# A change to a kernel

A Trainium2 kernel in Tile for eight cores. Each change is traced through the code before it is run; then its result is given, and at the end why.

## The inputs

From the reference program:

~~~python
kernel_name = 'mk_xattn_seq_d1_seqx_r4_61881b'
~~~

The reference program's inputs, by name, type and shape, before any split over the cores:

~~~text
x: bfloat16 [8, 512, 320]
ctx_2048: bfloat16 [8, 1601, 512]
fside_Bx4x4_0: bfloat16 [8, 4, 4]
L0_xattn_w_q: bfloat16 [320, 320]
L0_xattn_w_k: bfloat16 [512, 320]
L0_xattn_w_v: bfloat16 [512, 320]
L0_xattn_w_k_ip: bfloat16 [512, 320]
L0_xattn_w_v_ip: bfloat16 [512, 320]
L0_xattn_w_out: bfloat16 [320, 320]
L0_xattn_b_out: bfloat16 [320]
~~~

## The kernel

This version passes the check below. Lines that stand in the diff are not repeated here, as marked.

~~~python
# ... lines 1 to 4 stand in the diff
from concourse.libnrt import get_dma_mask_from_physical, logical_to_physical_core_id
from concourse.libnrt import PhysicalAddress
BF = mybir.dt.bfloat16
F32 = mybir.dt.float32
ALU = mybir.AluOpType
ACTF = mybir.ActivationFunctionType
AX = mybir.AxisListType
H, DH, D, C = 20, 16, 320, 512
# ... lines 13 to 19 stand in the diff
        "x": (ax, None, None),
        "ctx_2048": (ax, None, None),
        "fside_Bx4x4_0": (ax, None, None),
# ... lines 23 to 35 stand in the diff
    x, ctx, bbox = ins["x"], ins["ctx_2048"], ins["fside_Bx4x4_0"]
    wq, wk, wv = ins["L0_xattn_w_q"], ins["L0_xattn_w_k"], ins["L0_xattn_w_v"]
    wki, wvi = ins["L0_xattn_w_k_ip"], ins["L0_xattn_w_v_ip"]
    wo, bo = ins["L0_xattn_w_out"], ins["L0_xattn_b_out"]
# ... lines 40 to 55 stand in the diff
        wk_s = pool.tile([128, 4, 384], BF, name="wk_s")
        wv_s = pool.tile([128, 4, D], BF, name="wv_s")
# ... lines 58 to 135 stand in the diff
                pv = ps_p.tile([128, D], F32, name="pv", tag="pp")
                for c in range(4):
# ... lines 138 to 203 stand in the diff
                V.tensor_scalar(out=bx[:, :, 1:4:2], in0=bx[:, :, 1:4:2], scalar1=15.0, scalar2=None, op0=ALU.mult)
                inx = wpool.tile([128, 4], F32, name="inx")
                tmp = wpool.tile([128, 4], F32, name="tmp4")
                V.tensor_scalar(out=inx[:], in0=bx[:, :, 0], scalar1=cst[:, 12:13], scalar2=None, op0=ALU.is_le)
                V.tensor_scalar(out=tmp[:], in0=bx[:, :, 2], scalar1=cst[:, 12:13], scalar2=None, op0=ALU.is_ge)
                V.tensor_tensor(out=inx[:], in0=inx[:], in1=tmp[:], op=ALU.mult)
                iny = wpool.tile([128, 4, 4], F32, name="iny")
                tm2 = wpool.tile([128, 4, 4], F32, name="tm2")
                yb = cst[:, 13:17].unsqueeze(2).broadcast_to([128, 4, 4])
                V.tensor_tensor(out=iny[:], in0=yb, in1=bx[:, :, 1].unsqueeze(1).broadcast_to([128, 4, 4]), op=ALU.is_ge)
# ... lines 214 to 341 stand in the diff
~~~

## The check

Each version is built for the chip and then run in the instruction-level simulator with its race detector on. The run must end, and the outputs must be finite and agree with the reference within bounds. A version can fail by a data race, a semaphore race, a deadlock, NaN or inf, wrong values, a read of memory that it has not written, or a refusal by the build. The simulator fills memory that was never written with NaN and refuses most reads of bytes that still belong to an earlier tile. Tile gives a tile its slot at its first write; tiles of one tag take their slots in the order in which the code first writes them, while other ready work may be reordered; a deadlock over slots is found when the kernel is built. The race detector takes semaphore waits and drains, with what follows from them, as order. Queue order serves between TensorE's matmuls and transposes, except in the row-tile case below; on another engine it does not order a compute instruction's write after an earlier compute instruction's read, whatever the distance. It also counts as data races, when nothing orders them, two engines on one PSUM bank and 32-partition quadrant, reads included; two matmuls from different row tiles of one tiling mode into one bank and quadrant; and two Pool instructions in which different Q7 cores both read or both write the same 16 partitions, the cores being counted from each operand's start partition. A wait on an engine's compute instruction covers its earlier compute instructions. Most reads of SBUF or PSUM bytes last written under another tensor's name are refused, padding included.

## Change 1, to the kernel above

~~~diff
--- before.py
+++ after.py
@@ -1,4 +1,5 @@
 import numpy as np
+import ml_dtypes
 import concourse.bass as bass
 import concourse.tile as tile
 from concourse import mybir
@@ -13,7 +14,9 @@
 NQ, NK, NIP = 512, 1593, 8
 NT = 12
 KPAD = 1664
-VW_ = 17
+SHIFT = -20.0
+TRI = [128, 128, 64]
+STAGES = [[0, 1], [2, 3], [4, 5, 6, 7], [8, 9, 10, 11]]
 def input_shard_spec():
     ax = ("core_a", "core_b", "hbm")
     return {
@@ -23,13 +26,13 @@
     }
 def _constants():
     p = np.arange(128)
-    c = np.zeros((128, 160), np.float32)
+    c = np.zeros((128, 32), np.float32)
     c[:, 0:4] = ((p[:, None] % 64) // 16 == np.arange(4)).astype(np.float32)
     c[:, 4:12] = (p[:, None] // 16 == np.arange(8)).astype(np.float32)
     c[:, 12] = p % 32
     c[:, 13:17] = p[:, None] // 32 + 4 * np.arange(4)
-    c[:, 17] = (p % 64 < 57).astype(np.float32)
-    c[:, 32:160] = np.eye(128)
+    c[:, 17] = (p < 57).astype(np.float32)
+    c[:, 18] = ((p >= 64) & (p < 121)).astype(np.float32)
     return c
 def kernel(tc, ins, outs):
     nc = tc.nc
@@ -40,16 +43,20 @@
     out = outs[0]
     V, S, P, T = nc.vector, nc.scalar, nc.gpsimd, nc.tensor
     table = nc.inline_tensor(_constants(), name="consts_tab")
+    eye = nc.inline_tensor(np.eye(128, dtype=ml_dtypes.bfloat16), name="eye_tab")
     from contextlib import ExitStack
     with ExitStack() as st:
         pool = st.enter_context(tc.tile_pool(name="keep", bufs=1))
-        ppool = st.enter_context(tc.tile_pool(name="probs", bufs=24))
+        ppa = st.enter_context(tc.tile_pool(name="probs3", bufs=12))
+        ppb = st.enter_context(tc.tile_pool(name="probs2", bufs=12))
         wpool = st.enter_context(tc.tile_pool(name="work", bufs=2))
-        ps_s = st.enter_context(tc.psum_pool(name="ps_s", bufs=2))
-        ps_p = st.enter_context(tc.psum_pool(name="ps_p", bufs=2))
-        every = pool.tile([128, 4, 8, D], BF, name="every")
-        res = pool.tile([128, 4, D], BF, name="res")
-        cst = pool.tile([128, 160], F32, name="cst")
+        ps_a = st.enter_context(tc.psum_pool(name="ps_a", bufs=1))
+        ps_b = st.enter_context(tc.psum_pool(name="ps_b", bufs=1))
+        ps_p = st.enter_context(tc.psum_pool(name="ps_p", bufs=3))
+        every = [pool.tile([128, 8, D], BF, name=f"every{q}") for q in range(4)]
+        res = [pool.tile([128, D], BF, name=f"res{q}") for q in range(4)]
+        cst = pool.tile([128, 32], F32, name="cst")
+        ident = pool.tile([128, 128], BF, name="ident")
         xs = pool.tile([128, 4, D], BF, name="xs")
         cx = pool.tile([128, 13, C], BF, name="cx")
         wq_s = pool.tile([128, 3, 384], BF, name="wq_s")
@@ -58,78 +65,98 @@
         wki_s = pool.tile([128, 4, D], BF, name="wki_s")
         wvi_s = pool.tile([128, 4, D], BF, name="wvi_s")
         wo_s = pool.tile([128, 3, D], BF, name="wo_s")
+        wo_p = pool.tile([128, 5, D], BF, name="wo_p")
         bo_s = pool.tile([128, D], BF, name="bo_s")
         bb_s = pool.tile([128, 16], BF, name="bb_s")
-        nc.sync.dma_start(out=xs[:], in_=x[0].rearrange("(t p) d -> p t d", p=128))
-        nc.scalar.dma_start(out=cx[:, 0:4, :], in_=ctx[0, 0:512, :].rearrange("(t p) c -> p t c", p=128))
+        def ctx_load(eng, a, b):
+            eng.dma_start(out=cx[:, a:b, :], in_=ctx[0, a * 128:b * 128, :].rearrange("(t p) c -> p t c", p=128))
+        nc.sync.dma_start(out=xs[:, 0, :], in_=x[0, 0:128, :])
+        ctx_load(nc.scalar, 0, 2)
+        nc.gpsimd.dma_start(out=ident[:], in_=eye[:, :])
+        nc.sync.dma_start(out=wq_s[:, 0:2, 0:D], in_=wq[0:256, :].rearrange("(t p) d -> p t d", p=128))
+        nc.scalar.dma_start(out=wk_s[:, :, 0:D], in_=wk[:, :].rearrange("(t p) d -> p t d", p=128))
+        nc.sync.dma_start(out=wq_s[0:64, 2, 0:D], in_=wq[256:320, :])
         nc.gpsimd.dma_start(out=cst[:], in_=table[:, :])
-        nc.sync.dma_start(out=wq_s[:, 0:2, 0:D], in_=wq[0:256, :].rearrange("(t p) d -> p t d", p=128))
-        nc.sync.dma_start(out=wq_s[0:64, 2, 0:D], in_=wq[256:320, :])
-        nc.sync.dma_start(out=wk_s[:, :, 0:D], in_=wk[:, :].rearrange("(t p) d -> p t d", p=128))
-        nc.gpsimd.dma_start(out=cx[:, 4:8, :], in_=ctx[0, 512:1024, :].rearrange("(t p) c -> p t c", p=128))
-        nc.gpsimd.dma_start(out=cx[:, 8:12, :], in_=ctx[0, 1024:1536, :].rearrange("(t p) c -> p t c", p=128))
-        nc.gpsimd.dma_start(out=cx[0:65, 12, :], in_=ctx[0, 1536:1601, :])
+        ctx_load(nc.sync, 2, 4)
+        ctx_load(nc.sync, 4, 8)
+        nc.sync.dma_start(out=xs[:, 1:4, :], in_=x[0, 128:512, :].rearrange("(t p) d -> p t d", p=128))
+        ctx_load(nc.sync, 8, 12)
+        nc.sync.dma_start(out=cx[0:65, 12, :], in_=ctx[0, 1536:1601, :])
         nc.sync.dma_start(out=wv_s[:], in_=wv[:, :].rearrange("(t p) d -> p t d", p=128))
-        nc.gpsimd.dma_start(out=wki_s[:], in_=wki[:, :].rearrange("(t p) d -> p t d", p=128))
-        nc.gpsimd.dma_start(out=wvi_s[:], in_=wvi[:, :].rearrange("(t p) d -> p t d", p=128))
+        nc.sync.dma_start(out=wki_s[:], in_=wki[:, :].rearrange("(t p) d -> p t d", p=128))
+        nc.sync.dma_start(out=wvi_s[:], in_=wvi[:, :].rearrange("(t p) d -> p t d", p=128))
         nc.sync.dma_start(out=wo_s[:, 0:2, :], in_=wo[0:256, :].rearrange("(t p) d -> p t d", p=128))
         nc.sync.dma_start(out=wo_s[0:64, 2, :], in_=wo[256:320, :])
-        nc.gpsimd.dma_start(out=bo_s[:], in_=bo.rearrange("(o d) -> o d", o=1).broadcast_to([128, D]))
-        nc.gpsimd.dma_start(out=bb_s[:], in_=bbox[0].rearrange("(o m) c -> o (m c)", o=1).broadcast_to([128, 16]))
-        ident = pool.tile([128, 128], BF, name="ident")
-        V.tensor_copy(out=ident[:], in_=cst[:, 32:160])
-        P.memset(every[:], 0.0)
         xT = pool.tile([128, 3, NQ], BF, name="xT")
         QT = pool.tile([128, 3, NQ], BF, name="QT")
-        QM = pool.tile([128, 4, 3, 4, 128], BF, name="QM")
+        QM = [pool.tile([128, 3, 4, 128], BF, name=f"QM{q}") for q in range(4)]
         cxT = pool.tile([128, 4, KPAD], BF, name="cxT")
         cipT = pool.tile([128, 4, NIP], BF, name="cipT")
         KT = pool.tile([128, 3, KPAD], BF, name="KT")
         KP = pool.tile([128, 2, 128], BF, name="KP")
-        VA = pool.tile([128, 13, H, VW_], BF, name="VA")
-        P.memset(cxT[:, :, 1593:1600], 0.0)
-        P.memset(cxT[:, :, 1657:1664], 0.0)
-        P.memset(KP[:], 0.0)
-        P.memset(VA[:], 1.0)
+        VA = pool.tile([128, 13, H, 32], BF, name="VA")
         xb = pool.tile([128, 4, D], F32, name="xb")
+        on2 = [pool.tile([128, 5, 4, 32], BF, name=f"on{k}") for k in range(2)]
+        warm = pool.tile([128, 1], F32, name="warm")
+        V.memset(warm[:], 0.0)
         every_out = out.rearrange("b (t p) d -> p t b d", p=128)
-        tri = [128, 128, 64]
         with tc.manual_schedule(engines={mybir.EngineType.PE, mybir.EngineType.Activation}):
+            S.activation(out=warm[:], in_=warm[:], func=ACTF.Exp)
             P.tensor_copy(out=wq_s[:, 0:2, 320:384], in_=wq_s[:, 0:2, 256:320])
             P.tensor_copy(out=wq_s[0:64, 2, 320:384], in_=wq_s[0:64, 2, 256:320])
             P.tensor_copy(out=wk_s[:, :, 320:384], in_=wk_s[:, :, 256:320])
-            for c in range(3):
-                n = tri[c]
-                pt = ps_p.tile([128, 512], BF, name="pt", tag="pp")
-                for t in range(4):
-                    T.transpose(pt[0:n, t * 128:(t + 1) * 128], xs[:, t, c * 128:c * 128 + n], ident[:])
-                V.tensor_copy(out=xT[0:n, c, :], in_=pt[0:n, :])
-            def ctx_T(t):
+            P.memset(cxT[:, :, 1593:1600], 0.0)
+            P.memset(cxT[:, :, 1657:1664], 0.0)
+            P.memset(KP[:], 0.0)
+            for t in range(13):
+                P.memset(VA[:, t, :, :], 1.0)
+            P.memset(wo_p[:], 0.0)
+            for hh in range(4):
+                P.dma_start(out=wo_p[32 * hh:32 * hh + 16, :, :],
+                            in_=wo.rearrange("(u hh d) n -> hh d u n", u=5, hh=4)[hh])
+            for k in range(2):
+                P.memset(on2[k][:], 0.0)
+            P.dma_start(out=bo_s[:], in_=bo.rearrange("(o d) -> o d", o=1).broadcast_to([128, D]))
+            P.dma_start(out=bb_s[:], in_=bbox[0].rearrange("(o m) c -> o (m c)", o=1).broadcast_to([128, 16]))
+            def x_T(t):
+                pt = ps_p.tile([128, 3, 128], BF, name="pt", tag="pp")
+                for c in range(3):
+                    T.transpose(pt[0:TRI[c], c, :], xs[:, t, c * 128:c * 128 + TRI[c]], ident[:])
+                V.tensor_copy(out=xT[:, 0:2, t * 128:(t + 1) * 128], in_=pt[:, 0:2, :])
+                V.tensor_copy(out=xT[0:64, 2, t * 128:(t + 1) * 128], in_=pt[0:64, 2, :])
+            def ctx_T(t, early=False):
                 pt = ps_p.tile([128, 4, 128], BF, name="pt", tag="pp")
                 n = 128 if t < NT else 65
                 for c in range(4):
                     T.transpose(pt[:, c, 0:n], cx[0:n, t, c * 128:(c + 1) * 128], ident[0:n, 0:n])
                 if t < NT:
-                    V.tensor_copy(out=cxT[:, :, t * 128:(t + 1) * 128], in_=pt[:])
+                    if early:
+                        S.activation(out=cxT[:, :, t * 128:(t + 1) * 128], in_=pt[:], func=ACTF.Copy)
+                    else:
+                        V.tensor_copy(out=cxT[:, :, t * 128:(t + 1) * 128], in_=pt[:])
                 else:
                     V.tensor_copy(out=cxT[:, :, 1536:1593], in_=pt[:, :, 0:57])
                     V.tensor_copy(out=cxT[:, :, 1600:1657], in_=pt[:, :, 0:57])
                     V.tensor_copy(out=cipT[:], in_=pt[:, :, 57:65])
-            def q_proj(g):
+            def q_proj(g, lo, hi):
+                n = hi - lo
                 pq = ps_p.tile([128, 512], F32, name="pq", tag="pp")
                 for c in range(3):
-                    T.matmul(pq[:], lhsT=wq_s[0:tri[c], c, g * 128:(g + 1) * 128], rhs=xT[0:tri[c], c, :], start=c == 0, stop=c == 2)
-                V.tensor_copy(out=QT[:, g, :], in_=pq[:])
+                    T.matmul(pq[:, 0:n], lhsT=wq_s[0:TRI[c], c, g * 128:(g + 1) * 128], rhs=xT[0:TRI[c], c, lo:hi], start=c == 0, stop=c == 2)
+                V.tensor_copy(out=QT[:, g, lo:hi], in_=pq[:, 0:n])
+                if lo == 0:
+                    masks(0, g)
+            def masks(qb, g):
                 for hh in range(4):
-                    V.tensor_scalar(out=QM[:, :, g, hh, :], in0=QT[:, g, :].rearrange("p (b q) -> p b q", b=4),
+                    V.tensor_scalar(out=QM[qb][:, g, hh, :], in0=QT[:, g, qb * 128:(qb + 1) * 128],
                                     scalar1=cst[:, hh:hh + 1], scalar2=None, op0=ALU.mult)
             def k_proj(s, g):
-                lo, n = (s * 512, 512) if s < 3 else (1536, 128)
+                lo, n = (STAGES[s][0] * 128, len(STAGES[s]) * 128) if s < 4 else (1536, 128)
                 pk = ps_p.tile([128, 512], F32, name="pk", tag="pp")
                 for c in range(4):
                     T.matmul(pk[:, 0:n], lhsT=wk_s[:, c, g * 128:(g + 1) * 128], rhs=cxT[:, c, lo:lo + n], start=c == 0, stop=c == 3)
                 V.tensor_copy(out=KT[:, g, lo:lo + n], in_=pk[:, 0:n])
-                if s == 3 and g < 2:
+                if s == 4 and g < 2:
                     V.tensor_copy(out=KP[0:64, g, 0:64], in_=pk[0:64, 0:64])
                     V.tensor_copy(out=KP[64:128, g, 64:128], in_=pk[64:128, 0:64])
             def v_proj(t):
@@ -138,66 +165,77 @@
                     T.matmul(pv[:], lhsT=cxT[:, c, t * 128:(t + 1) * 128], rhs=wv_s[:, c, :], start=c == 0, stop=c == 3)
                 V.tensor_copy(out=VA[:, t, :, 0:16], in_=pv[:].rearrange("p (h d) -> p h d", h=H))
                 if t == NT:
-                    V.tensor_scalar(out=VA[:, t, :, 16:17], in0=VA[:, t, :, 16:17], scalar1=cst[:, 17:18], scalar2=None, op0=ALU.mult)
-            units = []
-            for s in range(3):
-                for pair in ((0, 1), (2, 3)):
-                    for t in range(4 * s, 4 * s + 4):
-                        for u in pair:
-                            units.append(("n", u, t))
-                for t in range(4 * s, 4 * s + 4):
-                    units.append(("n", 4, t))
-            units += [("p", 0, NT), ("p", 1, NT), ("u", 4, NT)]
-            chunks = [units[i:i + 3] for i in range(0, len(units), 3)]
-            def s_mm(qb, ch):
-                ps = ps_s.tile([128, 3, 512], F32, name="sc", tag="sc")
-                for i, (kind, u, t) in enumerate(ch):
+                    for u in range(5):
+                        k = 17 + (u % 2 if u < 4 else 0)
+                        V.tensor_scalar(out=VA[:, t, 4 * u:4 * u + 4, :], in0=VA[:, t, 4 * u:4 * u + 4, :],
+                                        scalar1=cst[:, k:k + 1], scalar2=None, op0=ALU.mult)
+            def bank_list(qb):
+                r = []
+                for s in range(4):
+                    for pair in ((0, 1), (2, 3)):
+                        for t in STAGES[s]:
+                            for u in pair:
+                                r.append((qb, "n", u, t))
+                    for t in STAGES[s]:
+                        r.append((qb, "n", 4, t))
+                r += [(qb, "p", 0, NT), (qb, "p", 1, NT), (qb, "n", 4, NT)]
+                return r
+            banks = []
+            for qb in range(4):
+                banks += bank_list(qb)
+            chunks = []
+            k = 0
+            while k < len(banks):
+                n = 3 if len(chunks) % 2 == 0 else 2
+                chunks.append(banks[k:k + n])
+                k += n
+            def s_mm(ci, ch):
+                big = ci % 2 == 0
+                n = len(ch)
+                ps = (ps_a if big else ps_b).tile([128, 3 if big else 2, 512], F32, name="sc", tag="sc")
+                pr = (ppa if big else ppb).tile([128, 3 if big else 2, 512], BF, name="pr", tag="pr")
+                for i, (qb, kind, u, t) in enumerate(ch):
                     if kind == "p":
-                        T.matmul(ps[:, i, :], lhsT=KP[:, u, :], rhs=QM[:, qb, u, :, :].rearrange("p h q -> p (h q)"), start=True, stop=True)
+                        T.matmul(ps[:, i, :], lhsT=KP[:, u, :], rhs=QM[qb][:, u, :, :].rearrange("p h q -> p (h q)"), start=True, stop=True)
                     else:
                         g, r = (u // 2, 64 * (u % 2)) if u < 4 else (2, 64 * (t % 2))
                         T.matmul(ps[:, i, :], lhsT=KT[r:r + 64, g, t * 128:(t + 1) * 128],
-                                 rhs=QM[r:r + 64, qb, g, :, :].rearrange("p h q -> p (h q)"), start=True, stop=True)
-                pr = ppool.tile([128, 3, 512], BF, name="pr", tag="pr")
-                S.activation(out=pr[:], in_=ps[:], func=ACTF.Exp, scale=0.25)
+                                 rhs=QM[qb][r:r + 64, g, :, :].rearrange("p h q -> p (h q)"), start=True, stop=True)
+                S.activation(out=pr[:, 0:n, :], in_=ps[:, 0:n, :], func=ACTF.Exp, bias=SHIFT, scale=0.25)
                 return pr
             acc = {}
-            first = {}
-            def av(qb, ch, pr, last):
-                if qb not in acc:
-                    acc[qb] = [ps_p.tile([128, H, VW_], F32, name="acc", tag="pp") for _ in range(2)]
-                    first[qb] = [True, True]
-                todo = []
-                for i, (kind, u, t) in enumerate(ch):
-                    for hh in range(4):
-                        for r in range(2):
-                            if kind == "p":
-                                h = 8 * u + 4 * r + hh
-                            else:
-                                h = 4 * u + hh
-                            if kind == "u" and r == 1:
-                                continue
-                            todo.append((i, hh, r, h, t))
-                for k, (i, hh, r, h, t) in enumerate(todo):
-                    rows = slice(64 * r, 64 * r + 64)
-                    T.matmul(acc[qb][r][:, h, :], lhsT=pr[rows, i, hh * 128:(hh + 1) * 128], rhs=VA[rows, t, h, :],
-                             start=first[qb][r], stop=True, skip_group_check=True)
-                    first[qb][r] = False
+            seen = set()
+            def av(ch, pr):
+                for i, (qb, kind, u, t) in enumerate(ch):
+                    if qb not in acc:
+                        acc[qb] = (ps_p.tile([128, 4, 128], F32, name="acc", tag="pp"), ps_p.tile([128, 1, 128], F32, name="acc5", tag="pp"))
+                    for v in ((2 * u, 2 * u + 1) if kind == "p" else (u,)):
+                        for hh in range(4):
+                            a, col = (acc[qb][0], v) if v < 4 else (acc[qb][1], 0)
+                            key = (qb, v == 4, hh)
+                            T.matmul(a[32 * hh:32 * hh + 32, col, :], lhsT=VA[:, t, 4 * v + hh, :], rhs=pr[:, i, hh * 128:(hh + 1) * 128],
+                                     start=key not in seen, stop=True, skip_group_check=True)
+                            seen.add(key)
             PI = pool.tile([128, 2, NQ], BF, name="PI")
             VWo = pool.tile([128, 2, D], BF, name="VWo")
-            def ip_part():
-                bdk = wpool.tile([128, 3, 8, NIP], BF, name="bdk")
-                bdv = wpool.tile([128, 3, 8, NIP], BF, name="bdv")
+            bdk = pool.tile([128, 3, 8, NIP], BF, name="bdk")
+            bdv = pool.tile([128, 3, 8, NIP], BF, name="bdv")
+            sip = pool.tile([128, 4, H, NIP], F32, name="sip")
+            mx = pool.tile([128, 4, H], F32, name="mx")
+            pn = pool.tile([128, 4, H, NIP], BF, name="pn")
+            mk = pool.tile([128, 4, 8], F32, name="mk")
+            def ip_kv():
                 for w, bd in ((wki_s, bdk), (wvi_s, bdv)):
                     pk = ps_p.tile([128, 3, NIP], F32, name="pki", tag="pp")
                     for g in range(3):
                         for c in range(4):
-                            T.matmul(pk[0:tri[g], g, :], lhsT=w[:, c, g * 128:g * 128 + tri[g]], rhs=cipT[:, c, :],
+                            T.matmul(pk[0:TRI[g], g, :], lhsT=w[:, c, g * 128:g * 128 + TRI[g]], rhs=cipT[:, c, :],
                                      start=c == 0, stop=c == 3)
                     for g in range(3):
-                        n = tri[g]
+                        n = TRI[g]
                         V.tensor_tensor(out=bd[0:n, g, :, :], in0=pk[0:n, g, :].unsqueeze(1).broadcast_to([n, 8, NIP]),
                                         in1=cst[0:n, 4:12].unsqueeze(2).broadcast_to([n, 8, NIP]), op=ALU.mult)
+            def ip_mask():
                 bx = wpool.tile([128, 4, 4], F32, name="bx")
                 V.tensor_copy(out=bx[:], in_=bb_s[:].rearrange("p (m c) -> p m c", m=4))
                 V.tensor_scalar(out=bx[:, :, 0:3:2], in0=bx[:, :, 0:3:2], scalar1=31.0, scalar2=None, op0=ALU.mult)
@@ -214,128 +252,197 @@
                 V.tensor_tensor(out=tm2[:], in0=yb, in1=bx[:, :, 3].unsqueeze(1).broadcast_to([128, 4, 4]), op=ALU.is_le)
                 V.tensor_tensor(out=iny[:], in0=iny[:], in1=tm2[:], op=ALU.mult)
                 V.tensor_tensor(out=iny[:], in0=iny[:], in1=inx[:].unsqueeze(1).broadcast_to([128, 4, 4]), op=ALU.mult)
-                mk = wpool.tile([128, 4, 8], F32, name="mk")
                 anyb = wpool.tile([128, 4], F32, name="anyb")
                 V.tensor_reduce(out=anyb[:], in_=iny[:], axis=AX.X, op=ALU.max)
                 V.tensor_scalar(out=mk[:, :, 0:4], in0=anyb[:].unsqueeze(2).broadcast_to([128, 4, 4]), scalar1=-10000.0, scalar2=None, op0=ALU.mult)
                 V.tensor_scalar(out=mk[:, :, 4:8], in0=iny[:], scalar1=10000.0, scalar2=-10000.0, op0=ALU.mult, op1=ALU.add)
-                sip = wpool.tile([128, 4, H, NIP], F32, name="sip")
-                for qb in range(4):
-                    pi = ps_p.tile([128, H, NIP], F32, name="pi", tag="pp")
-                    for g in range(3):
-                        n = tri[g]
-                        T.matmul(pi[:, 8 * g:8 * g + n // 16, :].rearrange("p h j -> p (h j)"), lhsT=QT[0:n, g, qb * 128:(qb + 1) * 128],
-                                 rhs=bdk[0:n, g, 0:n // 16, :].rearrange("p h j -> p (h j)"), start=True, stop=True)
-                    V.scalar_tensor_tensor(out=sip[:, qb, :, :], in0=pi[:], scalar=0.25,
-                                           in1=mk[:, qb, :].unsqueeze(1).broadcast_to([128, H, NIP]), op0=ALU.mult, op1=ALU.add)
-                mx = wpool.tile([128, 4, H], F32, name="mx")
+            def ip_score(qb):
+                pi = ps_p.tile([128, H, NIP], F32, name="pi", tag="pp")
+                for g in range(3):
+                    n = TRI[g]
+                    T.matmul(pi[:, 8 * g:8 * g + n // 16, :].rearrange("p h j -> p (h j)"), lhsT=QT[0:n, g, qb * 128:(qb + 1) * 128],
+                             rhs=bdk[0:n, g, 0:n // 16, :].rearrange("p h j -> p (h j)"), start=True, stop=True)
+                V.scalar_tensor_tensor(out=sip[:, qb, :, :], in0=pi[:], scalar=0.25,
+                                       in1=mk[:, qb, :].unsqueeze(1).broadcast_to([128, H, NIP]), op0=ALU.mult, op1=ALU.add)
+            def ip_max():
                 V.tensor_reduce(out=mx[:], in_=sip[:], axis=AX.X, op=ALU.max)
                 V.tensor_tensor(out=sip[:], in0=sip[:], in1=mx[:].unsqueeze(3).broadcast_to([128, 4, H, NIP]), op=ALU.subtract)
+            def ip_exp():
                 S.activation(out=sip[:], in_=sip[:], func=ACTF.Exp)
+            def ip_norm():
                 V.tensor_reduce(out=mx[:], in_=sip[:], axis=AX.X, op=ALU.add)
                 V.reciprocal(out=mx[:], in_=mx[:])
-                pn = wpool.tile([128, 4, H, NIP], BF, name="pn")
                 V.tensor_tensor(out=pn[:], in0=sip[:], in1=mx[:].unsqueeze(3).broadcast_to([128, 4, H, NIP]), op=ALU.mult)
-                for c, n in ((0, 128), (1, 32)):
-                    pt = ps_p.tile([128, 512], BF, name="pt", tag="pp")
-                    for qb in range(4):
-                        T.transpose(pt[0:n, qb * 128:(qb + 1) * 128],
-                                    pn[:, qb, 16 * c:16 * c + n // 8, :].rearrange("p h j -> p (h j)"), ident[:])
-                    V.tensor_copy(out=PI[0:n, c, :], in_=pt[0:n, :])
-                for g in range(3):
-                    n = tri[g]
-                    o, m = ((0, 64), (64, 64), (0, 32))[g]
-                    pw = ps_p.tile([128, D], F32, name="pw", tag="pp")
-                    T.matmul(pw[o:o + m, :], lhsT=bdv[0:n, g, 0:n // 16, :].rearrange("p h j -> p (h j)"), rhs=wo_s[0:n, g, :], start=True, stop=True)
-                    V.tensor_copy(out=VWo[o:o + m, g // 2, :], in_=pw[o:o + m, :])
+            def ip_T(c, n):
+                pt = ps_p.tile([128, 512], BF, name="pt", tag="pp")
+                for qb in range(4):
+                    T.transpose(pt[0:n, qb * 128:(qb + 1) * 128],
+                                pn[:, qb, 16 * c:16 * c + n // 8, :].rearrange("p h j -> p (h j)"), ident[:])
+                V.tensor_copy(out=PI[0:n, c, :], in_=pt[0:n, :])
+            def ip_vwo(g):
+                n = TRI[g]
+                o, m = ((0, 64), (64, 64), (0, 32))[g]
+                pw = ps_p.tile([128, D], F32, name="pw", tag="pp")
+                T.matmul(pw[o:o + m, :], lhsT=bdv[0:n, g, 0:n // 16, :].rearrange("p h j -> p (h j)"), rhs=wo_s[0:n, g, :], start=True, stop=True)
+                V.tensor_copy(out=VWo[o:o + m, g // 2, :], in_=pw[o:o + m, :])
+            def xb_add():
                 for t in range(4):
                     P.tensor_tensor(out=xb[:, t, :], in0=xs[:, t, :], in1=bo_s[:], op=ALU.add)
-            def finish(qb):
+            oTs = {}
+            def fin_a(qb):
                 a, b = acc[qb]
-                u = wpool.tile([128, H, VW_], F32, name="u")
-                V.tensor_copy(out=u[:], in_=a[:])
-                V.tensor_tensor(out=u[:], in0=u[:], in1=b[:], op=ALU.add)
-                rl = wpool.tile([128, H, 1], F32, name="rl")
-                V.reciprocal(out=rl[:], in_=u[:, :, 16:17])
-                on = wpool.tile([128, H, DH], BF, name="on")
-                V.tensor_tensor(out=on[:], in0=u[:, :, 0:16], in1=rl[:].broadcast_to([128, H, DH]), op=ALU.mult)
-                pt = ps_p.tile([128, 3, 128], BF, name="pt", tag="pp")
-                onf = on[:].rearrange("p h d -> p (h d)")
-                for c in range(3):
-                    T.transpose(pt[0:tri[c], c, :], onf[:, c * 128:c * 128 + tri[c]], ident[:])
-                oT = wpool.tile([128, 3, 128], BF, name="oT")
-                V.tensor_copy(out=oT[:, 0:2, :], in_=pt[:, 0:2, :])
-                V.tensor_copy(out=oT[0:64, 2, :], in_=pt[0:64, 2, :])
+                u = wpool.tile([128, 5, 4, 32], F32, name="u")
+                V.transpose(u[:, 0:4, :, :].rearrange("p u a d -> p (u a d)"), a[:].rearrange("p u q -> p (u q)"))
+                V.transpose(u[:, 4, :, :].rearrange("p a d -> p (a d)"), b[:, 0, :])
+                rl = wpool.tile([128, 5, 4, 1], F32, name="rl")
+                V.reciprocal(out=rl[:], in_=u[:, :, :, 16:17])
+                on = on2[qb % 2]
+                V.tensor_tensor(out=on[:, :, :, 0:16], in0=u[:, :, :, 0:16], in1=rl[:].broadcast_to([128, 5, 4, 16]), op=ALU.mult)
+                oT = wpool.tile([128, 5, 128], BF, name="oT")
+                V.transpose(oT[:].rearrange("p u q -> p (u q)"), on[:].rearrange("p u a d -> p (u a d)"))
+                oTs[qb] = oT
+            def fin_b(qb):
+                oT = oTs[qb]
                 po = ps_p.tile([128, D], F32, name="po", tag="pp")
                 qs = slice(qb * 128, (qb + 1) * 128)
                 T.matmul(po[:], lhsT=PI[:, 0, qs], rhs=VWo[:, 0, :], start=True, stop=False)
                 T.matmul(po[:], lhsT=PI[0:32, 1, qs], rhs=VWo[0:32, 1, :], start=False, stop=False)
-                for c in range(3):
-                    n = tri[c]
-                    T.matmul(po[:], lhsT=oT[0:n, c, :], rhs=wo_s[0:n, c, :], start=False, stop=c == 2)
-                V.tensor_tensor(out=res[:, qb, :], in0=po[:], in1=xb[:, qb, :], op=ALU.add)
-            for t in range(4):
-                ctx_T(t)
-            q_proj(0)
+                for u in range(5):
+                    T.matmul(po[:], lhsT=oT[:, u, :], rhs=wo_p[:, u, :], start=False, stop=u == 4)
+                V.tensor_tensor(out=res[qb][:], in0=po[:], in1=xb[:, qb, :], op=ALU.add)
+            cc = st.enter_context(tc.collective(replica_groups=[list(range(8))], shared_outs=[e[:] for e in every], sems=4))
+            def send(qb):
+                ev = every[qb]
+                recv = cc.sems[qb]
+                for arm in tc.SwitchCoreId([mybir.EngineType.Pool, mybir.EngineType.SP], n=128):
+                    r = arm.logical % 8
+                    dst = logical_to_physical_core_id(arm.logical - r, 0, trn_type="TRN2")
+                    pa = PhysicalAddress.from_phys(dst, node_id=0)
+                    if r:
+                        mask = get_dma_mask_from_physical(int(arm) % 128, dst)
+                        cc.remote_dma(ev[:, r, :], res[qb][:], remote_sem=recv, pid=pa.pnc, routing_id=pa.rid, dma_engine_mask=mask)
+                    else:
+                        if qb == 0:
+                            cc.wait_entry_barrier(synchronizes=[])
+                        nsem = sum(get_dma_mask_from_physical(logical_to_physical_core_id(arm.logical + k, 0, trn_type="TRN2"),
+                                                              int(arm) % 128).bit_count() for k in range(1, 8))
+                        nc.sync.dma_start(out=every_out[:, qb, 0, :], in_=res[qb][:])
+                        cc.wait_inc(recv, nsem, acquire=[ev[:]])
+                        nc.sync.dma_start(out=every_out[:, qb, 1:8, :], in_=ev[:, 1:8, :])
+            fill = []
+            def F(name, cost, fn, *a):
+                fill.append((name, cost, fn, a))
+            F("k01", 430, k_proj, 0, 1)
+            F("q2", 200, q_proj, 2, 0, 128)
+            F("k02", 430, k_proj, 0, 2)
+            def VF(ts):
+                for t in ts:
+                    F(f"v{t}", 540, v_proj, t)
+            for s in range(1, 4):
+                for t in STAGES[s]:
+                    F(f"c{t}", 250, ctx_T, t)
+                for g in range(3):
+                    F(f"k{s}{g}", 430 if s < 2 else 860, k_proj, s, g)
+                if s == 2:
+                    VF(range(0, 4))
+            F("c12", 250, ctx_T, 12)
+            for g in range(3):
+                F(f"k4{g}", 250, k_proj, 4, g)
+            VF(range(4, 8))
+            for t in range(1, 4):
+                F(f"x{t}", 200, x_T, t)
+            for g in range(3):
+                F(f"q{g}r", 500, q_proj, g, 128, 512)
+            for g in range(3):
+                F(f"m1{g}", 0, masks, 1, g)
+            VF(range(8, 13))
+            F("ipm", 0, ip_mask)
+            F("xb", 0, xb_add)
+            F("ipk", 900, ip_kv)
+            for qb in range(4):
+                F(f"ips{qb}", 250, ip_score, qb)
+            F("ipx", 0, ip_max)
+            for qb in range(2, 4):
+                for g in range(3):
+                    F(f"m{qb}{g}", 0, masks, qb, g)
+            fill = fill[::-1]
+            done = set()
+            def pop():
+                name, cost, fn, a = fill.pop()
+                fn(*a)
+                done.add(name)
+                return cost
+            x_T(0)
+            ctx_T(0, True)
+            ctx_T(1, True)
+            q_proj(0, 0, 128)
             k_proj(0, 0)
-            q_proj(1)
-            k_proj(0, 1)
-            q_proj(2)
-            k_proj(0, 2)
-            fill = []
-            for s in (1, 2):
-                for t in range(4 * s, 4 * s + 4):
-                    fill.append((ctx_T, t))
-                for g in range(3):
-                    fill.append((k_proj, s, g))
-            fill.append((ctx_T, 12))
-            for g in range(3):
-                fill.append((k_proj, 3, g))
-            for t in range(13):
-                fill.append((v_proj, t))
-            fill.append((ip_part,))
-            fill = fill[::-1]
+            q_proj(1, 0, 128)
+            def needs(b):
+                qb, kind, u, t = b
+                if kind == "p":
+                    r = {f"k4{u}"}
+                elif t == NT:
+                    r = {"k42"}
+                else:
+                    s = [i for i in range(4) if t in STAGES[i]][0]
+                    g = u // 2
+                    r = {f"k{s}{g}"} if (s, g) != (0, 0) else set()
+                if qb:
+                    r |= {f"m{qb}{u if kind == 'p' else u // 2}"}
+                elif u == 4:
+                    r |= {"q2"}
+                return r
+            later = []
             pend = []
-            for qb in range(4):
-                for ci, ch in enumerate(chunks):
-                    pr = s_mm(qb, ch)
-                    pend.append((qb, ci, ch, pr))
-                    if fill:
-                        for _ in range(2):
-                            if fill:
-                                f = fill.pop()
-                                f[0](*f[1:])
+            last_bank = {qb: max(i for i, ch in enumerate(chunks) if any(b[0] == qb for b in ch)) for qb in range(4)}
+            fill_done = None
+            hold_av = -1
+            ip_end = 0
+            def av_next(step):
+                ci, ch, pr = pend.pop(0)
+                av(ch, pr)
+                for qb in range(4):
+                    if last_bank[qb] == ci:
+                        fin_a(qb)
+                        return qb
+                return None
+            nch = len(chunks)
+            av_ok = lambda: pend and pend[0][0] <= cur - 2 and cur >= hold_av and all(f"v{b[3]}" in done for b in pend[0][1])
+            cur = 0
+            while cur < nch or pend or later:
+                ci = cur
+                if ci < nch:
+                    ch = chunks[ci]
+                    for b in ch:
+                        while not needs(b) <= done:
+                            pop()
+                    pr = s_mm(ci, ch)
+                    pend.append((ci, ch, pr))
+                budget = 800 if ci % 2 else 450
+                for item in [l for l in later if l[0] <= ci]:
+                    later.remove(item)
+                    item[1](*item[2])
+                    budget -= 300
+                while budget > 0:
+                    if av_ok() and (len(pend) > 12 or not fill):
+                        q = av_next(ci)
+                        budget -= 360
+                        if q is not None:
+                            t0 = max(ci + 4, ip_end)
+                            later.append((t0, fin_b, (q,)))
+                            later.append((t0, send, (q,)))
+                            hold_av = ci + 2
+                    elif fill:
+                        budget -= pop()
+                        if not fill:
+                            later.append((ci + 3, ip_exp, ()))
+                            later.append((ci + 6, ip_norm, ()))
+                            later.append((ci + 9, ip_T, (0, 128)))
+                            later.append((ci + 10, ip_T, (1, 32)))
+                            for g in range(3):
+                                later.append((ci + 4 + g, ip_vwo, (g,)))
+                            ip_end = ci + 12
                     else:
-                        n = 2 if len(pend) > 3 else 1
-                        while n and len(pend) > 2:
-                            q2, c2, ch2, pr2 = pend.pop(0)
-                            av(q2, ch2, pr2, c2 == len(chunks) - 1)
-                            if c2 == len(chunks) - 1:
-                                finish(q2)
-                            n -= 1
-            while pend:
-                q2, c2, ch2, pr2 = pend.pop(0)
-                av(q2, ch2, pr2, c2 == len(chunks) - 1)
-                if c2 == len(chunks) - 1:
-                    finish(q2)
-        ENG = [mybir.EngineType.Pool, mybir.EngineType.SP]
-        with tc.collective(replica_groups=[list(range(8))], shared_outs=[every[:]], sems=1) as cc:
-            (recv,) = cc.sems
-            for arm in tc.SwitchCoreId(ENG, n=128):
-                r = arm.logical % 8
-                dst = logical_to_physical_core_id(arm.logical - r, 0, trn_type="TRN2")
-                pa = PhysicalAddress.from_phys(dst, node_id=0)
-                if r:
-                    mask = get_dma_mask_from_physical(int(arm) % 128, dst)
-                    for qb in range(4):
-                        cc.remote_dma(every[:, qb, r, :], res[:, qb, :], remote_sem=recv, pid=pa.pnc, routing_id=pa.rid,
-                                      dma_engine_mask=mask)
-                else:
-                    cc.wait_entry_barrier(synchronizes=[])
-                    nsem = sum(get_dma_mask_from_physical(logical_to_physical_core_id(arm.logical + k, 0, trn_type="TRN2"),
-                                                          int(arm) % 128).bit_count() for k in range(1, 8))
-                    for qb in range(4):
-                        P.tensor_copy(out=every[:, qb, 0, :], in_=res[:, qb, :])
-                    cc.wait_inc(recv, 4 * nsem, acquire=[every[:]])
-        for qb in range(4):
-            nc.sync.dma_start(out=every_out[:, qb, :, :], in_=every[:, qb, :, :])
+                        break
+                cur += 1
~~~

### Trace

1. Hunks in order.
 - Constants: `cst` shrinks to 32 columns, row masks 17 and 18; identity becomes bf16 `eye_tab`.
 - Pools: `probs3`/`probs2` 12 slots each; `ps_a` 3 banks, `ps_b` 2, `ps_p` 3.
 - `every`, `res` and `QM` split per query block; the memset of `every` goes.
 - Loads reordered; `wo_p`, `on2`, `warm` added; `VA` 32 wide.
 - `x_T`, `q_proj(lo, hi)`, `masks`, five K stages.
 - Scores: chunks of 3 and 2 banks, exp bias -20. AV: output is now V-by-query, column tiles per `hh`.
 - The ip part split into functions; `fin_a`/`fin_b`; a `send` per block with four semaphores; a fill scheduler.

2. PSUM. Banks: 3 + 2 + 3 = 8, the full memory. `[128, 3, 512]` F32 is three banks, each matmul writes one. Within a chunk the row tiles `KT[r:r+64]` at 0 and 64 write different `i`, so different banks; a later chunk's tile takes the banks only after the exp has read them. This closes.

3. AV accumulation. `a[32 * hh:32 * hh + 32, col, :]` uses K=128, M=32. `key = (qb, v == 4, hh)` gives one `start` per bank and quadrant. By the Trainium skill's PSUM page, it clears that bank's bits on that quadrant only; later columns find clear bits and overwrite, then add. For `acc5`, only column 0 exists. All four quadrants get written before `fin_a` reads 128 partitions. Column tiles in different quadrants do not collide.

4. Tail keys. `cxT` holds keys at 1536..1592 and again 1600..1656, with gaps memset. For kind "p", score rows 0..63 belong to unit 2u and rows 64..127 to 2u+1. `VA` for t=12 is multiplied by column 17 (p < 57) for even units and unit 4, by column 18 (64 <= p < 121) for odd units. Column 16, the ones, is masked too, so sums are right. Unit 4 at t=12 reads `KT[0:64, 2, ...]`, group 2, matching the duplicated weight columns 320:384.

5. Transposes. VectorE transposes 32x32 blocks. Input `a[32hh+d, u, 32a+q]` becomes `u[32hh+q, u, a, d]`. Normalised by d=16 and transposed back: `oT[32hh+d, u, 32a+q]`. `wo_p[32hh+d, u]` is row `(u hh d)` of `wo`; rows d>=16 are zero and `on2` is zero there. Both operands are finite and agree. The `-20` factor cancels in the ratio.

6. Do `pr` slots deadlock? Run the scheduler. ci0 pops k01, q2; ci1 k02, c2, c3; ci2 k10, k11; ci3 k12, c4, c5; ci4 c6, c7; ci5 to 7 k20 to k22; ci8 to 10 v0 to v3; ci11 c8 to c11. At ci12, `len(pend)` is 13: AV of chunk 0 (v0, v1 done), then k30. From there one AV per chunk: ci17 pops v4, ci20 v7, AV of chunk 8 (t4, t5) is at ci20. ci25 forces m10 and pops v8; ci29 pops v12; AV of chunk 16 (t8, t9) is at ci28. `pend` never exceeds 13, against 24 slots.

7. Can `fin_b` be emitted before `PI` and `VWo` exist? `ip_end` stays 0 until the fill empties. ci30: ipk. ci31: ips0, ips1. ci32: ips2. ci33: AV 21 leaves 440, ips3 leaves 190, the zero-cost rest empties the fill, `ip_end` = 45, and AV 22 follows. Chunk 24, the last of block 0 (banks 60 to 62), is reached at ci34, so `t0 = max(38, 45)`. The exp is at 36, normalisation 39, `ip_T` 42 and 43, `ip_vwo` 37 to 39: all before 45. Margin is one step, but the order is fixed at build time.

8. `pp` slots. `acc` and `acc5` hold two of three, leaving one for projections, which VectorE empties. Block 1 ends at bank 125; chunk 50 holds 125, 126, 127, so block 2 starts before `fin_a(1)`. Four slots wanted? Banks 126 and 127 are units 0 and 1 and write only `acc`; `acc5` is first written at unit 4, after `fin_a(1)` frees two. A slot is taken at first write, so three suffice. Chunk 75 (188, 189) behaves alike. Chunk 100 has two banks in a 3-bank tile; exp takes `0:n`, written.

9. Order of producers: QM[0] is filled in `q_proj` at `lo == 0`; m1 follows q0r to q2r, which follow x1 to x3. `needs` covers K stages and q2. `wo_p` rows come by DMA after its memset, tracked by Tile. `x_T` leaves `pt[64:128, 2]` unwritten, and the read stops at 64.

10. Space in bytes: keep about 133184; probabilities 36864 + 24576; work about 8.4 KB. The total is near 203000 against about 212,800, with over 9 KiB spare.

11. Collective. Each sender raises `cc.sems[qb]` once per block by its mask count; the root waits `nsem`, the sum over seven senders, instead of `4 * nsem` on one. No semaphore is shared between blocks. After `acquire=[ev[:]]` the root reads only `ev[:, 1:8, :]`, all remotely written; row 0 goes from `res[qb]`. The dropped memset therefore leaves no unwritten read. The entry barrier is taken by the root once, in block 0.

12. Non-root cores now write no output. Earlier they stored an `every` that held only their own zeros, so their outputs could not have been compared with the reference. Whether those buffers are scanned for finiteness is not printed.

13. Operands: PSUM reads are on VectorE and ScalarE only; GpSimd works in SBUF. The float `bias=SHIFT` is an immediate, which ScalarE accepts by the Trainium skill's ScalarE page. Copy shares every table set with Exp.

14. Nothing followed to a failure. The riskiest new access is `fin_b(0)` reading `PI`/`VWo`, closed by `t0 = max(ci + 4, ip_end)` with `ip_end` set at ci33. Residual doubt lies in the collective held open across the schedule and unwritten non-root outputs. The forecast is a pass.

Verdict before the run: it passes the check (chance of passing: 73 in 100).

### Result

The version passed the check.

## Why change 1 passed

A near version deadlocked:

~~~text
concourse.bass_interp.DeadlockException: Deadlock detected!
Tile pr_689 (needed by I-693, InstActivation from kernel.py::204) is waiting for a slot of tag 'pr' (without tag= or offset=, a tile's tag is its name) of pool 'probs3' (bufs=12); all of that tag's slots are held by pr_251, pr_295, pr_336, pr_365, pr_388, pr_429, pr_452, pr_505, pr_537, pr_602, pr_631, pr_660.
Tile sc_765 (needed by I-767, InstMatmult from kernel.py::202) is waiting for a slot of tag 'sc' (without tag= or offset=, a tile's tag is its name) of pool 'ps_a' (bufs=1); all of that tag's slots are held by sc_688.
[cut]
~~~

From that version to this one (the hunks that bear on the fault; 3 others are left out):

~~~diff
--- before.py
+++ after.py
@@ -335,4 +336,7 @@
             F("q2", 200, q_proj, 2, 0, 128)
             F("k02", 430, k_proj, 0, 2)
+            def VF(ts):
+                for t in ts:
+                    F(f"v{t}", 540, v_proj, t)
             for s in range(1, 4):
                 for t in STAGES[s]:
@@ -340,16 +344,17 @@
                 for g in range(3):
                     F(f"k{s}{g}", 430 if s < 2 else 860, k_proj, s, g)
+                if s == 2:
+                    VF(range(0, 4))
             F("c12", 250, ctx_T, 12)
             for g in range(3):
                 F(f"k4{g}", 250, k_proj, 4, g)
+            VF(range(4, 8))
             for t in range(1, 4):
                 F(f"x{t}", 200, x_T, t)
             for g in range(3):
                 F(f"q{g}r", 500, q_proj, g, 128, 512)
-            for qb in range(1, 4):
-                for g in range(3):
-                    F(f"m{qb}{g}", 0, masks, qb, g)
-            for t in range(13):
-                F(f"v{t}", 540, v_proj, t)
+            for g in range(3):
+                F(f"m1{g}", 0, masks, 1, g)
+            VF(range(8, 13))
             F("ipm", 0, ip_mask)
             F("xb", 0, xb_add)
@@ -400,5 +409,8 @@
                 return None
             nch = len(chunks)
-            for ci in range(nch + 12):
+            av_ok = lambda: pend and pend[0][0] <= cur - 2 and cur >= hold_av and all(f"v{b[3]}" in done for b in pend[0][1])
+            cur = 0
+            while cur < nch or pend or later:
+                ci = cur
                 if ci < nch:
                     ch = chunks[ci]
@@ -413,23 +425,24 @@
                     item[1](*item[2])
                     budget -= 300
-                if fill:
-                    while fill and budget > 0:
-                        budget -= pop()
-                    if not fill:
-                        later.append((ci + 3, ip_exp, ()))
-                        later.append((ci + 6, ip_norm, ()))
-                        later.append((ci + 9, ip_T, (0, 128)))
-                        later.append((ci + 10, ip_T, (1, 32)))
-                        for g in range(3):
-                            later.append((ci + 4 + g, ip_vwo, (g,)))
-                else:
-                    while budget > 0 and pend and (ci >= nch or pend[0][0] <= ci - 2) and ci >= hold_av:
+                while budget > 0:
+                    if av_ok() and (len(pend) > 12 or not fill):
                         q = av_next(ci)
                         budget -= 360
                         if q is not None:
-                            later.append((ci + 4, fin_b, (q,)))
-                            later.append((ci + 4, send, (q,)))
+                            t0 = max(ci + 4, ip_end)
+                            later.append((t0, fin_b, (q,)))
+                            later.append((t0, send, (q,)))
                             hold_av = ci + 2
-                            break
-                if ci >= nch and not pend and not later:
-                    break
+                    elif fill:
+                        budget -= pop()
+                        if not fill:
+                            later.append((ci + 3, ip_exp, ()))
+                            later.append((ci + 6, ip_norm, ()))
+                            later.append((ci + 9, ip_T, (0, 128)))
+                            later.append((ci + 10, ip_T, (1, 32)))
+                            for g in range(3):
+                                later.append((ci + 4 + g, ip_vwo, (g,)))
+                            ip_end = ci + 12
+                    else:
+                        break
+                cur += 1
~~~

The most fragile place is the stock of `pr` tiles. Score chunks alternate between `probs3` and `probs2`, 12 slots each, and a slot comes back only after `av` has read its tile.

In the near version, AV sat in the else branch of `if fill:`, so nothing was released until the fill list was empty. That list costs 22030 against 450 or 800 a step, and its V projections came after all K work. Chunk 24 is the thirteenth 3-bank chunk. The message fits it: `pr_689`, needed by an `InstActivation`, waits while 12 `probs3` tiles are held. `sc_765` waits behind `sc_688`, likely that chunk's scores, in the single `ps_a` slot. TensorE and ScalarE keep written order under `manual_schedule`, so the later AV matmuls cannot come forward.

This version interleaves AV through `if av_ok() and (len(pend) > 12 or not fill):`. `VF(range(0, 4))`, `VF(range(4, 8))` and `VF(range(8, 13))` have the V tiles ready in time. At ci12 `pend` reaches 13, chunk 0 is consumed, and 13 is never exceeded: at most seven 3-bank tiles are pending.

The rule, `pr` slots freed only after their emitted readers, comes from the code and the message. The deadlock arose at build, so nothing reached a chip.

The trace in hindsight. The forecast was right. Step 6 decided it. Its recount holds: chunk 0 at ci12, v4 at ci17, chunk 8 and v7 at ci20, v8 at ci25, chunk 16 at ci28, v12 at ci29.

Step 7 also recounts: the fill empties at ci33, chunk 24 follows at ci34, and `t0` is 45 after the last `ip_T` at 43. Steps 8 and 10 hold: three `pp` slots suffice, and the keep pool comes to 133184 bytes.

Step 4 is loose in one detail: `KT[0:64, 2, ...]` comes from weight columns 256:320, while their copies in 320:384 fill rows 64 to 127, which unit 4 reads at odd `t`; nothing turns on it. Step 14 named `fin_b(0)` as riskiest, while the near version broke at the `pr` slots that step 6 had closed.

The result settles step 12's doubt for this check: outputs left unwritten on non-root cores did not fail it.

To carry over. Where a scheduler in the kernel emits producers ahead of their consumers on engines kept in written order, count the tiles pending at each step against the tag's slots, and check that each consumer's other inputs are emitted before the slots run out.
